# Expert-block row loads reissued from the scalar engine's DMA queue, and the second expert matmul regrouped on the tensor engine

A Trainium2 kernel in raw Bass, reviewed for correctness before it was run.

## The reference

~~~python
import numpy as np
import jax
import jax.numpy as jnp
def _softmax(x, axis=-1):
    return jax.nn.softmax(x, axis=axis)
def _gelu(x):
    return jax.nn.gelu(x, approximate=True)
def _silu(x):
    return jax.nn.silu(x)
def _sigmoid(x):
    return jax.nn.sigmoid(x)
def _layernorm(x, axis=-1, eps=1e-05):
    m = jnp.mean(x, axis=axis, keepdims=True)
    v = jnp.var(x, axis=axis, keepdims=True)
    return (x - m) / jnp.sqrt(v + eps)
def _scatter_add(tgt, idx, src, axis=0):
    return tgt.at[idx].add(src)
def _segment_sum(src, seg, n):
    return jax.ops.segment_sum(src, seg, n)
kernel_name = 'mk_early_fusion_d1_tok_img768_r4_8e5db4'
def setup_inputs(seed: int=0):
    np.random.seed(seed)
    _w = jnp.asarray
    def _rec_inputs():
        import jax
        import jax.numpy as jnp
        _rk = jax.random.key(seed)
        x = -0.000596345 + 1.00056 * jax.random.normal(jax.random.fold_in(_rk, 1), (2, 3, 64, 64), jnp.float32)
        txt = -0.000190561 + 0.886117 * jax.random.normal(jax.random.fold_in(_rk, 2), (2, 32, 192), jnp.float32)
        return (x, txt)
    x, txt = _rec_inputs()
    def _L0_tok_setup():
        import jax, jax.numpy as jnp
        import numpy as np
        B = 16
        IMG = 64
        CH = 3
        EMBED = 64
        GP = 16
        PRE = [1, 2, 4]
        N_LEVELS = 3
        FUSED = EMBED * N_LEVELS
        def hilbert_flat_indices(n):
            t = np.arange(n * n, dtype=np.int64)
            x = np.zeros(n * n, dtype=np.int64)
            y = np.zeros(n * n, dtype=np.int64)
            s = 1
            while s < n:
                rx = 1 & t // 2
                ry = 1 & (t ^ rx)
                swap = ry == 0
                flip = swap & (rx == 1)
                x = np.where(flip, s - 1 - x, x)
                y = np.where(flip, s - 1 - y, y)
                x2 = np.where(swap, y, x)
                y2 = np.where(swap, x, y)
                x, y = (x2, y2)
                x = x + s * rx
                y = y + s * ry
                t = t // 4
                s *= 2
            return y * n + x
        def _level(x, idx, W, b, p, gp):
            Bsz, C, H, _ = x.shape
            h = H // p
            t = x.reshape(Bsz, C, h, p, h, p).transpose(0, 2, 4, 3, 5, 1).reshape(Bsz, h * h, p * p * C)
            t = t[:, idx]
            t = t.reshape(Bsz, h * h // gp, gp * p * p * C)
            return t @ W.T + b
        def _interp_linear(x, n_out):
            L = x.shape[1]
            pos = (jnp.arange(n_out, dtype=jnp.float32) + 0.5) * (L / n_out) - 0.5
            pos = jnp.clip(pos, 0.0, L - 1)
            i0 = jnp.floor(pos).astype(jnp.int32)
            i1 = jnp.minimum(i0 + 1, L - 1)
            w = (pos - i0).astype(x.dtype)
            return x[:, i0] * (1.0 - w)[None, :, None] + x[:, i1] * w[None, :, None]
        key = jax.random.key(seed)
        ks = jax.random.split(key, 9)
        inp = {'x': jax.random.normal(ks[0], (B, CH, IMG, IMG), jnp.float32)}
        for i, p in enumerate(PRE):
            din = CH * p * p * GP
            inp[f'W{i}'] = jax.random.normal(ks[1 + 2 * i], (EMBED, din), jnp.float32) * din ** (-0.5)
            inp[f'b{i}'] = jax.random.normal(ks[2 + 2 * i], (EMBED,), jnp.float32) * 0.02
        inp['Wf'] = jax.random.normal(ks[7], (FUSED, FUSED), jnp.float32) * FUSED ** (-0.5)
        inp['bf'] = jax.random.normal(ks[8], (FUSED,), jnp.float32) * 0.02
        for i, p in enumerate(PRE):
            inp[f'idx{i}'] = jnp.asarray(hilbert_flat_indices(IMG // p), jnp.int32)
        return inp
    _L0_tok_all = _L0_tok_setup()
    _L0_tok_in = {k: v for k, v in _L0_tok_all.items() if k in ('W0', 'b0', 'W1', 'b1', 'W2', 'b2', 'Wf', 'bf', 'idx0', 'idx1', 'idx2')}
    del _L0_tok_all
    def _L0_attn_setup():
        import jax, jax.numpy as jnp
        import numpy as np
        DIM = 192
        NUM_HEADS = 12
        HEAD_DIM = DIM // NUM_HEADS
        HIDDEN = int(DIM * 4.0)
        EPS = 1e-08
        def layer_norm(x, w, b):
            mu = jnp.mean(x, axis=-1, keepdims=True)
            var = jnp.mean(jnp.square(x - mu), axis=-1, keepdims=True)
            return (x - mu) * jax.lax.rsqrt(var + EPS) * w + b
        def linear_attention(x, qkv_w, qkv_b, proj_w, proj_b):
            B, N, C = x.shape
            qkv = (x @ qkv_w + qkv_b).reshape(B, N, 3, NUM_HEADS, HEAD_DIM)
            qkv = qkv.transpose(2, 0, 3, 1, 4)
            q, k, v = (qkv[0], qkv[1], qkv[2])
            q = jax.nn.elu(q) + 1.0
            k = jax.nn.elu(k) + 1.0
            kv = jnp.einsum('bhsd,bhse->bhde', k, v)
            z = 1.0 / jnp.einsum('bhsd,bhd->bhs', q, k.sum(axis=-2))
            out = jnp.einsum('bhde,bhsd,bhs->bhse', kv, q, z)
            out = out.transpose(0, 2, 1, 3).reshape(B, N, C)
            return out @ proj_w + proj_b
        key = jax.random.key(seed)
        ks = jax.random.split(key, 10)
        s = 0.02
        return {'x': jax.random.normal(ks[0], (16, 1024, DIM), dtype=jnp.float32), 'qkv_w': jax.random.normal(ks[1], (DIM, 3 * DIM), dtype=jnp.float32) * s, 'qkv_b': jnp.zeros((3 * DIM,), dtype=jnp.float32), 'proj_w': jax.random.normal(ks[2], (DIM, DIM), dtype=jnp.float32) * s, 'proj_b': jnp.zeros((DIM,), dtype=jnp.float32), 'fc1_w': jax.random.normal(ks[3], (DIM, HIDDEN), dtype=jnp.float32) * s, 'fc1_b': jnp.zeros((HIDDEN,), dtype=jnp.float32), 'fc2_w': jax.random.normal(ks[4], (HIDDEN, DIM), dtype=jnp.float32) * s, 'fc2_b': jnp.zeros((DIM,), dtype=jnp.float32), 'ln1_w': jnp.ones((DIM,), dtype=jnp.float32), 'ln1_b': jnp.zeros((DIM,), dtype=jnp.float32), 'ln2_w': jnp.ones((DIM,), dtype=jnp.float32), 'ln2_b': jnp.zeros((DIM,), dtype=jnp.float32)}
    _L0_attn_all = _L0_attn_setup()
    _L0_attn_in = {k: v for k, v in _L0_attn_all.items() if k in ('qkv_w', 'qkv_b', 'proj_w', 'proj_b', 'fc1_w', 'fc1_b', 'fc2_w', 'fc2_b', 'ln1_w', 'ln1_b', 'ln2_w', 'ln2_b')}
    del _L0_attn_all
    def _L0_ffn_setup():
        import jax, jax.numpy as jnp
        import numpy as np
        E, TOPK = (32, 2)
        D, HID, BOT, OUT = (192, 512, 64, 192)
        B, S = (2, 128)
        key = jax.random.key(seed)
        ks = jax.random.split(key, 7)
        p = lambda k, shape: jax.random.normal(k, shape, dtype=jnp.float32) * 0.02
        return {'x': jax.random.normal(ks[0], (B, S, D), dtype=jnp.float32), 'gate_w': p(ks[1], (E, D)), 'W1': p(ks[2], (E, D, HID)), 'b1': jnp.zeros((E, HID), jnp.float32), 'W2': p(ks[3], (E, HID, HID)), 'b2': jnp.zeros((E, HID), jnp.float32), 'W3': p(ks[4], (E, HID, BOT)), 'b3': jnp.zeros((E, BOT), jnp.float32), 'Wl': p(ks[5], (E, BOT, OUT)), 'bl': jnp.zeros((E, OUT), jnp.float32)}
    _L0_ffn_all = _L0_ffn_setup()
    _L0_ffn_in = {k: v for k, v in _L0_ffn_all.items() if k in ('gate_w', 'W1', 'b1', 'W2', 'b2', 'W3', 'b3', 'Wl', 'bl')}
    del _L0_ffn_all
    return {'x': x, 'txt': txt, 'L0_tok_W0': _L0_tok_in['W0'], 'L0_tok_b0': _L0_tok_in['b0'], 'L0_tok_W1': _L0_tok_in['W1'], 'L0_tok_b1': _L0_tok_in['b1'], 'L0_tok_W2': _L0_tok_in['W2'], 'L0_tok_b2': _L0_tok_in['b2'], 'L0_tok_Wf': _L0_tok_in['Wf'], 'L0_tok_bf': _L0_tok_in['bf'], 'L0_tok_idx0': _L0_tok_in['idx0'], 'L0_tok_idx1': _L0_tok_in['idx1'], 'L0_tok_idx2': _L0_tok_in['idx2'], 'L0_attn_qkv_w': _L0_attn_in['qkv_w'], 'L0_attn_qkv_b': _L0_attn_in['qkv_b'], 'L0_attn_proj_w': _L0_attn_in['proj_w'], 'L0_attn_proj_b': _L0_attn_in['proj_b'], 'L0_attn_fc1_w': _L0_attn_in['fc1_w'], 'L0_attn_fc1_b': _L0_attn_in['fc1_b'], 'L0_attn_fc2_w': _L0_attn_in['fc2_w'], 'L0_attn_fc2_b': _L0_attn_in['fc2_b'], 'L0_attn_ln1_w': _L0_attn_in['ln1_w'], 'L0_attn_ln1_b': _L0_attn_in['ln1_b'], 'L0_attn_ln2_w': _L0_attn_in['ln2_w'], 'L0_attn_ln2_b': _L0_attn_in['ln2_b'], 'L0_ffn_gate_w': _L0_ffn_in['gate_w'], 'L0_ffn_W1': _L0_ffn_in['W1'], 'L0_ffn_b1': _L0_ffn_in['b1'], 'L0_ffn_W2': _L0_ffn_in['W2'], 'L0_ffn_b2': _L0_ffn_in['b2'], 'L0_ffn_W3': _L0_ffn_in['W3'], 'L0_ffn_b3': _L0_ffn_in['b3'], 'L0_ffn_Wl': _L0_ffn_in['Wl'], 'L0_ffn_bl': _L0_ffn_in['bl']}
def reference(x, txt, L0_tok_W0, L0_tok_b0, L0_tok_W1, L0_tok_b1, L0_tok_W2, L0_tok_b2, L0_tok_Wf, L0_tok_bf, L0_tok_idx0, L0_tok_idx1, L0_tok_idx2, L0_attn_qkv_w, L0_attn_qkv_b, L0_attn_proj_w, L0_attn_proj_b, L0_attn_fc1_w, L0_attn_fc1_b, L0_attn_fc2_w, L0_attn_fc2_b, L0_attn_ln1_w, L0_attn_ln1_b, L0_attn_ln2_w, L0_attn_ln2_b, L0_ffn_gate_w, L0_ffn_W1, L0_ffn_b1, L0_ffn_W2, L0_ffn_b2, L0_ffn_W3, L0_ffn_b3, L0_ffn_Wl, L0_ffn_bl):
    import jax
    import jax.numpy as jnp
    def _L0_tok_ref(x, W0, b0, W1, b1, W2, b2, Wf, bf, idx0, idx1, idx2):
        import jax, jax.numpy as jnp
        import numpy as np
        B = 16
        IMG = 64
        CH = 3
        EMBED = 64
        GP = 16
        PRE = [1, 2, 4]
        N_LEVELS = 3
        FUSED = EMBED * N_LEVELS
        def hilbert_flat_indices(n):
            t = np.arange(n * n, dtype=np.int64)
            x = np.zeros(n * n, dtype=np.int64)
            y = np.zeros(n * n, dtype=np.int64)
            s = 1
            while s < n:
                rx = 1 & t // 2
                ry = 1 & (t ^ rx)
                swap = ry == 0
                flip = swap & (rx == 1)
                x = np.where(flip, s - 1 - x, x)
                y = np.where(flip, s - 1 - y, y)
                x2 = np.where(swap, y, x)
                y2 = np.where(swap, x, y)
                x, y = (x2, y2)
                x = x + s * rx
                y = y + s * ry
                t = t // 4
                s *= 2
            return y * n + x
        def _level(x, idx, W, b, p, gp):
            Bsz, C, H, _ = x.shape
            h = H // p
            t = x.reshape(Bsz, C, h, p, h, p).transpose(0, 2, 4, 3, 5, 1).reshape(Bsz, h * h, p * p * C)
            t = t[:, idx]
            t = t.reshape(Bsz, h * h // gp, gp * p * p * C)
            return t @ W.T + b
        def _interp_linear(x, n_out):
            L = x.shape[1]
            pos = (jnp.arange(n_out, dtype=jnp.float32) + 0.5) * (L / n_out) - 0.5
            pos = jnp.clip(pos, 0.0, L - 1)
            i0 = jnp.floor(pos).astype(jnp.int32)
            i1 = jnp.minimum(i0 + 1, L - 1)
            w = (pos - i0).astype(x.dtype)
            return x[:, i0] * (1.0 - w)[None, :, None] + x[:, i1] * w[None, :, None]
        Ws = [(idx0, W0, b0, PRE[0]), (idx1, W1, b1, PRE[1]), (idx2, W2, b2, PRE[2])]
        outs = [_level(x, idx, W, b, p, GP) for idx, W, b, p in Ws]
        n_tokens = outs[0].shape[1]
        outs = [outs[0]] + [_interp_linear(o, n_tokens) for o in outs[1:]]
        y = jnp.concatenate(outs, axis=-1)
        return y @ Wf.T + bf
    def _L0_attn_ref(x, qkv_w, qkv_b, proj_w, proj_b, fc1_w, fc1_b, fc2_w, fc2_b, ln1_w, ln1_b, ln2_w, ln2_b):
        import jax, jax.numpy as jnp
        import numpy as np
        DIM = 192
        NUM_HEADS = 12
        HEAD_DIM = DIM // NUM_HEADS
        HIDDEN = int(DIM * 4.0)
        EPS = 1e-08
        def layer_norm(x, w, b):
            mu = jnp.mean(x, axis=-1, keepdims=True)
            var = jnp.mean(jnp.square(x - mu), axis=-1, keepdims=True)
            return (x - mu) * jax.lax.rsqrt(var + EPS) * w + b
        def linear_attention(x, qkv_w, qkv_b, proj_w, proj_b):
            B, N, C = x.shape
            qkv = (x @ qkv_w + qkv_b).reshape(B, N, 3, NUM_HEADS, HEAD_DIM)
            qkv = qkv.transpose(2, 0, 3, 1, 4)
            q, k, v = (qkv[0], qkv[1], qkv[2])
            q = jax.nn.elu(q) + 1.0
            k = jax.nn.elu(k) + 1.0
            kv = jnp.einsum('bhsd,bhse->bhde', k, v)
            z = 1.0 / jnp.einsum('bhsd,bhd->bhs', q, k.sum(axis=-2))
            out = jnp.einsum('bhde,bhsd,bhs->bhse', kv, q, z)
            out = out.transpose(0, 2, 1, 3).reshape(B, N, C)
            return out @ proj_w + proj_b
        y = linear_attention(layer_norm(x, ln1_w, ln1_b), qkv_w, qkv_b, proj_w, proj_b)
        x = x + y
        h = layer_norm(x, ln2_w, ln2_b)
        h = jax.nn.gelu(h @ fc1_w + fc1_b, approximate=False) @ fc2_w + fc2_b
        return x + h
    def _L0_ffn_ref(x, gate_w, W1, b1, W2, b2, W3, b3, Wl, bl):
        import jax, jax.numpy as jnp
        import numpy as np
        E, TOPK = (32, 2)
        D, HID, BOT, OUT = (192, 512, 64, 192)
        B, S = (2, 128)
        Bz, Sl, d = x.shape
        xt = x.reshape(-1, d)
        scores = jax.nn.softmax(xt @ gate_w.T, axis=-1)
        topk_w, topk_idx = jax.lax.top_k(scores, TOPK)
        topk_w = topk_w / (topk_w.sum(-1, keepdims=True) + 1e-20)
        gelu = lambda v: jax.nn.gelu(v, approximate=False)
        h = gelu(jnp.einsum('nd,edh->enh', xt, W1) + b1[:, None, :])
        h = gelu(jnp.einsum('enh,ehg->eng', h, W2) + b2[:, None, :])
        z = jnp.einsum('eng,egb->enb', h, W3) + b3[:, None, :]
        out_all = jnp.einsum('enb,ebo->eno', z, Wl) + bl[:, None, :]
        sel = jnp.take_along_axis(out_all.transpose(1, 0, 2), topk_idx[:, :, None], axis=1)
        y = (sel * topk_w[:, :, None]).sum(axis=1)
        return y.reshape(Bz, Sl, OUT)
    h = _L0_tok_ref(x, L0_tok_W0, L0_tok_b0, L0_tok_W1, L0_tok_b1, L0_tok_W2, L0_tok_b2, L0_tok_Wf, L0_tok_bf, L0_tok_idx0, L0_tok_idx1, L0_tok_idx2)
    h = jnp.concatenate([h, txt], axis=1)
    h = h + _L0_attn_ref(_layernorm(h, axis=-1), L0_attn_qkv_w, L0_attn_qkv_b, L0_attn_proj_w, L0_attn_proj_b, L0_attn_fc1_w, L0_attn_fc1_b, L0_attn_fc2_w, L0_attn_fc2_b, L0_attn_ln1_w, L0_attn_ln1_b, L0_attn_ln2_w, L0_attn_ln2_b)
    h = h + _L0_ffn_ref(_layernorm(h, axis=-1), L0_ffn_gate_w, L0_ffn_W1, L0_ffn_b1, L0_ffn_W2, L0_ffn_b2, L0_ffn_W3, L0_ffn_b3, L0_ffn_Wl, L0_ffn_bl)
    return h
_drawn_inputs = setup_inputs
def setup_inputs(seed=0):
    import zlib
    import numpy as np
    out = dict(_drawn_inputs(seed))
    spreads = {'L0_attn_qkv_b': (0.0, 0.468),
     'L0_attn_proj_b': (0.0, 0.1),
     'L0_attn_fc1_b': (0.0, 0.47),
     'L0_attn_fc2_b': (0.0, 0.1),
     'L0_attn_ln1_w': (1.0, 0.6),
     'L0_attn_ln1_b': (0.0, 0.8),
     'L0_attn_ln2_w': (1.0, 0.6),
     'L0_attn_ln2_b': (0.0, 0.8),
     'L0_ffn_b1': (0.0, 0.8),
     'L0_ffn_b2': (0.0, 0.8),
     'L0_ffn_b3': (0.0, 0.8),
     'L0_ffn_bl': (0.0, 0.8)}
    factors = {'L0_tok_b0': 4.508,
     'L0_tok_b1': 4.547,
     'L0_tok_b2': 4.082,
     'L0_attn_qkv_w': 6.664,
     'L0_attn_proj_w': 3.2,
     'L0_ffn_W1': 8.0,
     'L0_ffn_W2': 8.0,
     'L0_ffn_W3': 8.0,
     'L0_ffn_Wl': 8.0}
    for name, (base, spread) in spreads.items():
        noise = np.random.default_rng([zlib.crc32(name.encode()), seed]).standard_normal(out[name].shape)
        drawn = base * np.exp(spread * noise) if base else spread * noise
        out[name] = jnp.asarray(drawn.astype(out[name].dtype))
    for name, factor in factors.items():
        out[name] = (out[name] * factor).astype(out[name].dtype)
    return out
~~~

## The kernel before

This version passed the check below.

Parts that the change does not touch are left out, as marked.

~~~python
from contextlib import ExitStack
import concourse.bass as bass
from concourse import mybir
ALU = mybir.AluOpType
ACT = mybir.ActivationFunctionType
AX_X = mybir.AxisListType.X
F32 = mybir.dt.float32
BF16 = mybir.dt.bfloat16
I32 = mybir.dt.int32
U32 = mybir.dt.uint32
NBATCH, CH, IMG = 2, 3, 64
TXT = 32
EMB = 64
D = 192
NIMG = IMG * IMG // 16
NTOK = NIMG + TXT
HEAD = 16
HID = 768
E = 32
EHID, BOT = 512, 64
LEVELS = ((1, 5, 6), (2, 3, 24), (4, 1, 96))
TC = 96
NC = NBATCH * NTOK // TC
CPB = NTOK // TC
NT = NBATCH * NTOK
DH = D // 2
SLOTS = 128
MAXB = 2 * NT // SLOTS + E
SHARED = 11520
WBUF = 4
NUMBER, ACTIVE, SPENT, EXPERT, SLOT = range(5)
NQ = 42
GROUPS = [(4 * g, min(4, NQ - 4 * g)) for g in range(11)]
PAIRS = [(2 * i, 0 if i < 16 else 1 if i < 20 else 2) for i in range(21)]
def dram_views(a):
# ... lines 36 to 42 left out
    v["i2"] = a["L0_tok_idx2"].rearrange("(p k) -> p k", k=2)
    return v
def column(ap):
    return ap.rearrange("(n o) -> n o", o=1)
def row(ap):
    return ap.rearrange("(o n) -> o n", o=1)
def fusion_kernel(nc, a, out):
    rows = nc.dram_tensor("expert_rows", [(MAXB + 3) * SLOTS, D], F32, kind="Internal").ap()
    dv = dram_views(a)
    out_chunks = out.rearrange("b (c p) d -> (b c) p d", p=TC)
    with ExitStack() as ctx:
        def sb(name, shape, dt=F32):
            return ctx.enter_context(nc.sbuf_tensor(name, shape, dt))
        def sem(name):
            return ctx.enter_context(nc.semaphore(name))
        shared = sb("shared", [128, SHARED])
        def carver(start=0):
            at = [start]
            def carve(name, shape):
# ... lines 62 to 67 left out
                if len(shape) == 3:
                    return v.rearrange("p (a b) -> p a b", b=shape[2])
                return v.rearrange("p (a b c) -> p a b c", b=shape[2], c=shape[3]) if len(shape) == 4 else v
            return carve
        early, late, attn = carver(), carver(), carver(3 * NC * D)
        routing = carver(3 * NC * D + 6 * NT)
        bank = [ctx.enter_context(nc.psum_tensor(f"bank{i}", [128, 512], F32)) for i in range(8)]
# ... lines 75 to 125 left out
        table = sb("table", [1, 5, TC], I32); total = sb("total", [1, 3], I32); total_f = sb("total_f", [1, 2])
        ew1 = sb("ew1", [DH + 1, WBUF, 2, EHID]); ew2 = sb("ew2", [128, WBUF, 4, EHID]); ew3 = sb("ew3", [128, WBUF, 4 * BOT])
        ewl = sb("ewl", [BOT + 1, WBUF, D]); eb2 = sb("eb2", [128, WBUF, EHID])
        zero = sb("zero", [SLOTS, D])
        bx = sb("bx", [SLOTS, D]); bxT = sb("bxT", [DH + 1, 2, SLOTS]); bh1 = sb("bh1", [SLOTS, EHID]); bh1T = sb("bh1T", [128, 4, SLOTS])
        bpre = sb("bpre", [SLOTS, EHID]); bh2 = sb("bh2", [SLOTS, EHID]); bh2T = sb("bh2T", [128, 4, SLOTS])
        bw3 = sb("bw3", [128, 4 * BOT]); bzT = sb("bzT", [BOT + 1, SLOTS]); by = sb("by", [SLOTS, D])
        base = an
        picked_y = h1T[0:TC, :, 0:2 * D].rearrange("p c (k d) -> p c k d", k=2)
# ... lines 135 to 150 left out
        s_dest = sem("row_numbers_ready"); s_fact = sem("facts_ready"); s_tab = sem("tables_spread")
        s_sc = sem("tokens_scattered"); s_xl = sem("block_loaded"); s_xt = sem("block_turned"); s_xc = sem("block_x_ready")
        s_kl = sem("expert_loaded"); s_w1 = sem("block_w1_done"); s_h1 = [sem(f"block_h1_half_{g}") for g in range(2)]
        s_t1 = sem("block_h1_turned"); s_h1T = [sem(f"block_h1T_half_{g}") for g in range(2)]
# ... lines 155 to 158 left out
        s_zd = sem("zeros_stored"); s_yfree = sem("block_y_free")
        s_ew = [sem(f"expert_weights_{s}") for s in range(WBUF)]
        s_pk = sem("rows_picked"); s_o1 = sem("weighted"); s_fin = sem("out_ready"); s_zero = sem("zeros_ready"); s_out = sem("out_stored")
        s_dc = sem("vector_chain"); s_pc = sem("pool_chain"); s_ac = sem("scalar_chain"); s_ones = sem("ones_rows")
        block = ctx.enter_context(nc.Block())
        def lookup(eng, t, at, lo, hi):
            return eng.value_load(table[0:1, t, bass.ds(at, 1)], min_val=lo, max_val=hi)
        def blocks(eng):
            return eng.value_load(total[0:1, 0:1], min_val=2 * NT // SLOTS, max_val=MAXB)
        def blocks_but_one(eng):
            return eng.value_load(total[0:1, 2:3], min_val=2 * NT // SLOTS - 1, max_val=MAXB - 1)
        def chained(eng, s):
            count = [0]
            def link(ins):
                count[0] += 1
                ins.then_inc(s, 1)
                eng.wait_ge(s, count[0])
            return link
        def load_expert(sp, k, s):
            e = lookup(sp, ACTIVE, k, 0, E - 1)
            def at(name):
                return a[name][bass.ds(e, 1)]
            sp.dma_start(ew1[0:DH, s, :, :], at("L0_ffn_W1").rearrange("o (k p) h -> p (o k) h", p=DH)).then_inc(s_ew[s], 16)
            sp.dma_start(ew1[DH:DH + 1, s, 1, :], at("L0_ffn_b1")).then_inc(s_ew[s], 16)
# ... lines 183 to 189 left out
        def _(sp):
# ... lines 191 to 200 left out
            sp.wait_ge(s_zero, 1)
            sp.dma_start(rows.rearrange("(k p) d -> p k d", p=SLOTS),
                         zero[:, :].unsqueeze(1).to_broadcast([SLOTS, MAXB + 3, D])).then_inc(s_zd, 16)
            sp.wait_ge(s_sched, 1)
            rounds = sp.value_load(total[0:1, 1:2], min_val=1, max_val=E // WBUF)
            def tell_loaded(s, loads):
                sp.wait_ge(s_ew[s], loads)
                sp.nop(nofuse=True).then_inc(s_kl, 1)
            with sp.Fori(0, rounds) as i:
                for j in range(WBUF):
                    if j:
                        sp.wait_ge(s_xl, 16)
                    k = sp.snap(i * WBUF + j)
                    sp.wait_ge(s_wl, lookup(sp, SPENT, k, 1, MAXB + 1))
                    sp.nop(nofuse=True)
                    load_expert(sp, k, (j + 1) % WBUF)
                    if j:
                        tell_loaded(j, i * 112 + 112)
# ... lines 219 to 224 left out
        def _(pool):
# ... lines 226 to 263 left out
            pool.dma_start(proj_w[0:DH, :, :], a["L0_attn_proj_w"].rearrange("(k p) n -> p k n", p=DH)).then_inc(s_aw, 16)
            pool.dma_start(proj_w[DH:DH + 1, 1, :], row(a["L0_attn_proj_b"])).then_inc(s_aw, 16)
            for i, name in enumerate(("ln1_w", "ln1_b", "ln2_w", "ln2_b")):
                for k in range(2):
                    pool.dma_start(lnw[:, i, k:k + 1], column(a[f"L0_attn_{name}"][k * DH:(k + 1) * DH])).then_inc(s_aw, 16)
            pool.dma_start(fc1_w[:, :, :], a["L0_attn_fc1_w"].rearrange("(k p) n -> p k n", p=DH)).then_inc(s_aw, 16)
            pool.dma_start(fc2_w[:, :, :], a["L0_attn_fc2_w"].rearrange("(k p) n -> p k n", p=128)).then_inc(s_aw, 16)
            for k in range(6):
                pool.dma_start(fc1_b[:, k:k + 1], column(a["L0_attn_fc1_b"][k * 128:(k + 1) * 128])).then_inc(s_aw, 16)
            pool.dma_start(fc2_bc[:, :], row(a["L0_attn_fc2_b"]).to_broadcast([TC, D])).then_inc(s_aw, 16)
            pool.wait_ge(s_st, 1)
            link(pool.tensor_scalar(var_e[:, :], mv[:, :, 1], 1e-5, None, ALU.add))
            link(pool.tensor_tensor(r1[:, :], var_e[:, :], minus_half[0:TC, :], ALU.pow))
            link(pool.tensor_tensor(rt[:, :], r1[:, :], r1[:, :], ALU.mult))
            link(pool.tensor_tensor(rt[:, :], rt[:, :], mv[:, :, 1], ALU.mult))
            link(pool.tensor_scalar(rt[:, :], rt[:, :], 1e-8, None, ALU.add))
            link(pool.tensor_tensor(r2[:, :], rt[:, :], minus_half[0:TC, :], ALU.pow))
            pool.tensor_tensor(r12[:, :], r1[:, :], r2[:, :], ALU.mult).then_inc(s_r, 1)
            pool.wait_ge(s_r, 1)
            for t in (oT, xT):
                link(pool.memset(t[DH:DH + 1, 1, :], 1.0))
            link(pool.memset(bzT[BOT:BOT + 1, :], 1.0))
            link(pool.memset(bxT[DH:DH + 1, 1, :], 1.0))
            pool.memset(vt[:, :, :, DH:DH + 1], 1.0).then_inc(s_ones, 1)
            pool.wait_ge(s_st, 2)
            link(pool.tensor_scalar(var_e[:, :], mv[:, :, 1], 1e-8, None, ALU.add))
            pool.tensor_tensor(r1[:, :], var_e[:, :], minus_half[0:TC, :], ALU.pow).then_inc(s_r, 1)
            pool.wait_ge(s_aw, 16 * 21)
            for c in range(NC):
                link(pool.tensor_tensor(base[:, c, :], h[:, c, :], x2t[:, c, :], ALU.add))
                pool.tensor_tensor(base[:, c, :], base[:, c, :], fc2_bc[:, :], ALU.add).then_inc(s_base, 1)
            pool.wait_ge(s_st, 3)
            link(pool.tensor_scalar(var_e[:, :], mv[:, :, 1], 1e-5, None, ALU.add))
            pool.tensor_tensor(r1[:, :], var_e[:, :], minus_half[0:TC, :], ALU.pow).then_inc(s_r, 1)
            pool.wait_ge(s_dest, 1)
            pool.wait_ge(s_zd, 16)
            for c in range(NC):
                for k in range(2):
                    pool.indirect_dma_start(out=rows[:, :], out_offset=bass.IndirectOffsetOnAxis(ap=dest[:, c, k:k + 1], axis=0),
                                            in_=norm[:, c, :], in_offset=None).then_inc(s_sc, 16)
            pool.wait_ge(s_sc, 16 * 2 * NC)
            def load_block(b1):
                pool.dma_start(bx[:, :], rows[bass.ds(b1 * SLOTS, SLOTS), :]).then_inc(s_xl, 16)
            def store_block(b1):
                pool.wait_ge(s_by, b1 + 1)
                pool.nop(nofuse=True)
                pool.dma_start(rows[bass.ds(b1 * SLOTS, SLOTS), :], by[:, :]).then_inc(s_ys, 16)
                pool.wait_ge(s_ys, b1 * 16)
                pool.nop(nofuse=True).then_inc(s_yfree, 1)
            pool.nop(nofuse=True).then_inc(s_yfree, 1)
            pool.wait_ge(s_sched, 1)
            nb = blocks(pool)
            load_block(1)
            for b1 in (1, 2):
                pool.wait_ge(s_xt, b1)
                load_block(b1 + 1)
            with pool.Fori(1, nb) as b1:
                pool.wait_ge(s_xt, b1 + 2)
                pool.nop(nofuse=True)
                load_block(b1 + 3)
                store_block(b1)
            store_block(nb)
            for c in range(NC):
                for k in range(2):
                    pool.indirect_dma_start(out=picked_y[:, c, k, :], out_offset=None, in_=rows[:, :],
                                            in_offset=bass.IndirectOffsetOnAxis(ap=dest[:, c, k:k + 1], axis=0)
                                            ).then_inc(s_pk, 16)
        @block.vector
        def _(dve):
            link = chained(dve, s_dc)
            dve.memset(zero[:, :], 0.0).then_inc(s_zero, 1)
            dve.wait_ge(s_idx, 48)
            for (at, n), bits in zip(((0, 32), (32, 8), (40, 2)), (5, 3, 1)):
                dve.tensor_scalar(hi_i[:, at:at + n], idx[:, at:at + n], bits, None, ALU.logical_shift_right)
                last = dve.tensor_scalar(lo_i[:, at:at + n], idx[:, at:at + n], (1 << bits) - 1, None, ALU.bitwise_and)
            link(last)
            dve.tensor_copy(hi_bf[:, :], hi_i[:, :]).then_inc(s_hi, 1)
            link(dve.tensor_copy(lo_f[:, :], lo_i[:, :]))
            dve.wait_ge(s_id, 3)
            for l, (at, n) in enumerate(((0, 32), (32, 8), (40, 2))):
                w = 1 << LEVELS[l][1]
                last = dve.tensor_tensor(lo_mask[l][:, :, :], iota_lo[:, 0:w].unsqueeze(1).to_broadcast([128, n, w]),
                                         lo_f[:, at:at + n].unsqueeze(2).to_broadcast([128, n, w]), ALU.is_equal)
            link(last)
            dve.tensor_scalar(part[:, :], neg_part[:, :], -1.0, None, ALU.mult)
            dve.wait_ge(s_off, 3)
            for l, (t, n) in enumerate(((hat1, 64), (hat2, 16))):
                p = t.shape[0]
                link(dve.tensor_scalar(t[:, :, :], hat_t[0:p, :, :], n / NIMG, 0.5 * n / NIMG - 0.5, ALU.mult, ALU.add))
                dve.tensor_scalar(t[:, :, :], t[:, :, :], 0.0, float(n - 1), ALU.max, ALU.min).then_inc(s_hatp, 1)
            for i, (q, l) in enumerate(PAIRS):
                f, w = LEVELS[l][2], 1 << LEVELS[l][1]
                q0 = q - (0, 32, 40)[l]
                dve.wait_ge(s_gat, i + 1)
                tmp = picked[:, i % 2, :].rearrange("p (k f w) -> p k f w", k=2, w=w)
                link(dve.tensor_tensor(tmp, bank[6 + i % 2][:, 0:384].rearrange("p (k f w) -> p k f w", k=2, w=w),
                                       lo_mask[l][:, q0:q0 + 2, :].unsqueeze(2).to_broadcast([128, 2, f, w]), ALU.mult))
                dst = feat[l][:, :, :].rearrange("p b (k f) -> p k b f", f=f // 2)[:, q0:q0 + 2]
                src = picked[:, i % 2, :].rearrange("p (k b f w) -> p k b f w", k=2, b=2, w=w)
                dve.tensor_reduce(dst, src, AX_X, ALU.add).then_inc(s_pick, 1)
# ... lines 364 to 380 left out
            def normalise(dst, src, scale, c):
                return dve.tensor_scalar(dst[:, c, :], src[:, c, :], mv[:, c, 0:1], scale[:, c:c + 1],
                                         ALU.subtract, ALU.mult)
            def turned(first, k_lnw):
# ... lines 385 to 398 left out
            for c in range(NC):
                last = normalise(an, h, r1, c)
            link(last)
            dve.wait_ge(s_aw, 16 * 21)
            turned(0, 0)
# ... lines 404 to 460 left out
            for c in range(NC):
                last = dve.max(top[:, c, :], sc[:, c, :])
            link(last)
            for c in range(NC):
                last = dve.max_index(topi[:, c, :], top[:, c, :], sc[:, c, :])
            link(last)
            link(dve.tensor_copy(topf[:, :, :], topi[:, :, 0:2]))
            for k in range(2):
                last = dve.tensor_tensor(oneh[:, k, :, :], iota_slot[0:TC, 0:E].unsqueeze(1).to_broadcast([TC, NC, E]),
                                         topf[:, :, k:k + 1].to_broadcast([TC, NC, E]), ALU.is_equal)
            link(last)
            ins = dve.tensor_tensor(sel[:, :, :], oneh[:, 0, :, :], oneh[:, 1, :, :], ALU.add)
            ins.then_inc(s_sel, 1)
# ... lines 474 to 482 left out
            link(dve.tensor_tensor(rank[:, :, :], bank[5][0:TC, NC * E:2 * NC * E].rearrange("p (c e) -> p c e", c=NC),
                                   pre[:, 0:NC, :], ALU.add))
            link(dve.tensor_scalar(due[:, :], pre[:, NC, :], float(SLOTS - 1), None, ALU.add))
            link(dve.tensor_copy(blk_i[:, :], due[:, :]))
            link(dve.tensor_scalar(blk_i[:, :], blk_i[:, :], SLOTS.bit_length() - 1, None, ALU.logical_shift_right))
            dve.tensor_scalar(blk[:, 1, :], pre[:, NC, :], 0.0, None, ALU.is_gt)
            link(dve.tensor_copy(blk[:, 0, :], blk_i[:, :]))
# ... lines 490 to 496 left out
            link(dve.tensor_tensor(before[:, :, :], upto, blk[:, :, :], ALU.subtract))
            link(dve.tensor_scalar(row_0[:, :], before[:, 0, :], 1.0, float(SLOTS), ALU.add, ALU.mult))
            link(dve.tensor_tensor(place[:, :, :], rank[:, :, :], row_0[:, :].unsqueeze(1).to_broadcast([TC, NC, E]), ALU.add))
            for k in range(2):
# ... lines 501 to 503 left out
            dve.nop(nofuse=True).then_inc(s_dest, 1)
            link(dve.tensor_scalar(due[:, :], before[:, 1, :], float(WBUF), None, ALU.add))
            for t, (limit, count) in enumerate(((before[:, 0, :], blk[:, 1, :]), (upto[:, 1, :], ones[0:TC, 0:E]),
                                                (due[:, :], blk[:, 0, :]), (before[:, 0, :], ones[0:TC, 0:E]))):
                last = dve.scalar_tensor_tensor(out=facts[:, t, :], in0=limit, scalar=part[0:TC, 0:1], in1=count,
                                                op0=ALU.is_le, op1=ALU.mult)
            link(last)
            link(dve.tensor_reduce(fact[:, :], facts[:, :, :], AX_X, ALU.add))
            dve.tensor_scalar(fact[:, ACTIVE:ACTIVE + 1], fact[:, ACTIVE:ACTIVE + 1], float(E - 1), None, ALU.min)
# ... lines 513 to 516 left out
            link(dve.tensor_scalar(total[0:1, 2:3], total_f[0:1, 0:1], -1.0, None, ALU.add))
            link(dve.tensor_scalar(total_f[0:1, 1:2], total_f[0:1, 1:2], float(WBUF - 1), None, ALU.add))
            link(dve.tensor_copy(total[0:1, 1:2], total_f[0:1, 1:2]))
            link(dve.tensor_scalar(total[0:1, 1:2], total[0:1, 1:2], WBUF.bit_length() - 1, None, ALU.logical_shift_right))
            dve.wait_ge(s_tab, 1)
            link(dve.tensor_copy(table[0:1, 0:4, :], bank[6][0:1, 0:4 * TC].rearrange("p (t n) -> p t n", t=4)))
            link(dve.tensor_scalar(table[0:1, SLOT, :], table[0:1, NUMBER, :], WBUF - 1, None, ALU.bitwise_and))
            dve.nop(nofuse=True).then_inc(s_sched, 1)
            def copy_turned(dst, src, done):
                for g in range(2):
                    dve.tensor_copy(dst[:, 2 * g:2 * g + 2, :],
                                    src[:, g * 2 * SLOTS:(g + 1) * 2 * SLOTS].rearrange("p (k s) -> p k s", k=2)).then_inc(done[g], 1)
            def copy_h1(b1):
                dve.wait_ge(s_t1, b1)
                dve.nop(nofuse=True)
                copy_turned(bh1T, bank[2], s_h1T)
            def add_b2(b1, at):
                slot = lookup(dve, SLOT, at, 0, WBUF - 1)
                dve.wait_ge(s_w2, b1)
                dve.nop(nofuse=True)
                for g in range(2):
                    f = slice(g * EHID // 2, (g + 1) * EHID // 2)
                    dve.tensor_tensor(bpre[:, f], bank[1][:, f], eb2[:, bass.ds(slot, 1), f].rearrange("p o f -> p (o f)"),
                                      ALU.add).then_inc(s_pre[g], 1)
            def copy_h2(b1):
# ... lines 542 to 544 left out
            def add_b3(b1, at):
                e1 = lookup(dve, EXPERT, at, 1, E)
                dve.wait_ge(s_w3, b1)
                dve.nop(nofuse=True)
                dve.tensor_scalar(bzT[0:BOT, :], bank[5][0:BOT, 0:SLOTS], b3T[:, bass.ds(e1, 1)], None, ALU.add).then_inc(s_z, 1)
            nb = blocks(dve)
            copy_h1(1)
            with dve.Fori(0, nb - 1) as b:
                b1 = dve.snap(b + 1)
                add_b2(b1, b)
                copy_h2(b1)
                copy_h1(b1 + 1)
                add_b3(b1, b)
            add_b2(nb, nb - 1)
            copy_h2(nb)
            add_b3(nb, nb - 1)
            dve.wait_ge(s_pk, 16 * 2 * NC)
            for c in range(NC):
# ... lines 563 to 567 left out
        def _(act):
# ... lines 569 to 594 left out
                act.activation(t[:, :, :], t[:, :, :], ACT.Relu, scale=-1.0, bias=1.0).then_inc(s_hat, 1)
            act.wait_ge(s_wT, 1)
            act.copy(w2T[:, :, :], bank[0][0:96, :].rearrange("p (g e) -> p g e", g=8)).then_inc(s_wTc, 1)
            act.wait_ge(s_wT, 2)
            act.copy(w0T[:, :], bank[1][0:48, 0:64]).then_inc(s_wTc, 1)
            act.copy(w1T[:, :, :], bank[1][0:96, 64:192].rearrange("p (g e) -> p g e", g=2)).then_inc(s_wTc, 1)
            act.copy(wfT[:, 2, :], bank[1][0:EMB, 192:384]).then_inc(s_wTc, 1)
            act.wait_ge(s_wT, 3)
            act.copy(wfT[:, 0:2, :], bank[2][0:EMB, 0:384].rearrange("p (l d) -> p l d", l=2)).then_inc(s_wTc, 1)
            act.wait_ge(s_wT, 4)
            act.copy(gateT[:, :, :], bank[3][0:DH, 0:64].rearrange("p (k e) -> p k e", k=2)).then_inc(s_wTc, 1)
            act.copy(b3T[:, 1:E + 1], bank[3][0:BOT, 320:352]).then_inc(s_wTc, 1)
            act.wait_ge(s_fT, 1)
            act.copy(f0T[:, :], bank[0][0:48, :]).then_inc(s_fTc, 1)
            act.wait_ge(s_y, 1)
            act.wait_ge(s_tw, 16 * 10)
            act.activation(y0T[:, :], bank[2][0:EMB, :], ACT.Identity, bias=tb[:, 0:1]).then_inc(s_yc, 1)
            act.wait_ge(s_g, 1)
            act.copy(g1[:, :], bank[4][:, 0:D]).then_inc(s_gc, 1)
            act.wait_ge(s_g, 2)
            act.copy(g2[:, :], bank[5][0:32, 0:D]).then_inc(s_gc, 1)
            for i in range(4):
                act.wait_ge(s_q, i + 1)
                if i >= 2:
                    act.wait_ge(s_qc, i - 1)
                act.activation(qe[:, i % 2, :], bank[4 + i][0:DH, 0:NTOK], ACT.Exp).then_inc(s_qe, 1)
            for c in range(NC):
                act.wait_ge(s_kv, c + 1)
                if c >= 2:
                    act.wait_ge(s_kc, c - 1)
                act.activation(ke[:, c % 2, :], bank[c % 2][0:TC, 0:D], ACT.Exp).then_inc(s_vc, 1)
                act.copy(vt[:, c, :, 0:DH], bank[c % 2][0:TC, D:2 * D].rearrange("p (m e) -> p m e", m=2)).then_inc(s_ke, 1)
            for i in range(12):
                f, b = i // 2, i % 2
                act.wait_ge(s_f1, i + 1)
                act.activation(h1T[:, f, b * NTOK:(b + 1) * NTOK], bank[4 + i % 4][:, 0:NTOK], ACT.Gelu,
                               bias=fc1_b[:, f:f + 1]).then_inc(s_f1c, 1)
            act.wait_ge(s_mx, 1)
            act.activation(sc[:, :, :], sc[:, :, :], ACT.Exp).then_inc(s_ex, 1)
            act.wait_ge(s_sched, 1)
            def copy_x(b1):
                act.wait_ge(s_xt, b1)
                act.nop(nofuse=True)
                act.copy(bxT[0:DH, :, :], bank[4][0:DH, 0:2 * SLOTS].rearrange("p (k s) -> p k s", k=2)).then_inc(s_xc, 1)
            def gelu_1(b1):
                act.wait_ge(s_w1, b1)
                act.nop(nofuse=True)
                for g in range(2):
                    f = slice(g * EHID // 2, (g + 1) * EHID // 2)
                    act.activation(bh1[:, f], bank[0][:, f], ACT.Gelu).then_inc(s_h1[g], 1)
            def gelu_2(b1):
                for g in range(2):
                    f = slice(g * EHID // 2, (g + 1) * EHID // 2)
                    act.wait_ge(s_pre[g], b1)
                    act.nop(nofuse=True)
                    act.activation(bh2[:, f], bpre[:, f], ACT.Gelu).then_inc(s_h2[g], 1)
            def fetch_w3(at, fetched=True):
                slot = lookup(act, SLOT, at, 0, WBUF - 1)
                if fetched:
                    act.wait_ge(s_w3, at)
                    act.nop(nofuse=True)
                act.copy(bw3[:, :], ew3[:, bass.ds(slot, 1), :].rearrange("p o f -> p (o f)")).then_inc(s_w3c, 1)
            def copy_y(b1):
                act.wait_ge(s_wl, b1 + 1)
                act.nop(nofuse=True)
                act.wait_ge(s_yfree, b1)
                act.nop(nofuse=True)
                act.copy(by[:, :], bank[6][0:SLOTS, 0:D]).then_inc(s_by, 1)
            act.nop(nofuse=True).then_inc(s_by, 1)
            nb = blocks(act)
            copy_x(1)
            gelu_1(1)
            fetch_w3(0, fetched=False)
            copy_x(2)
            gelu_2(1)
            gelu_1(2)
            copy_x(3)
            fetch_w3(1)
            most = blocks_but_one(act)
            with act.Fori(1, most) as last:
                b1 = act.snap(last + 1)
                gelu_2(b1)
                gelu_1(b1 + 1)
                copy_y(last)
                copy_x(b1 + 2)
                fetch_w3(b1)
            gelu_2(nb)
            copy_y(most)
            copy_y(nb)
        @block.tensor
        def _(pe):
            pe.wait_ge(s_hi, 1)
            pe.wait_ge(s_id, 3)
            def spread(g):
                q, n = GROUPS[g]
                if g >= 2:
                    pe.wait_ge(s_hot, g - 1)
                for k in range(n):
                    ins = pe.matmul(bank[4 + g % 2][:, k * 128:(k + 1) * 128], hi_bf[:, q + k:q + k + 1].to_broadcast([128, 128]),
                                    ident_bf[:, :], start=True, stop=True)
                ins.then_inc(s_bc, 1)
            def gather(g):
                q, n = GROUPS[g]
                pe.wait_ge(s_hot, g + 1)
                if g == 0:
                    pe.wait_ge(s_x, 16)
                if g == 8:
                    pe.wait_ge(s_xr, 12)
                for k in range(0, n, 2):
                    i = (q + k) // 2
                    l = PAIRS[i][1]
                    rows = (x0, x1r, x2r)[l][:, :, :].rearrange("p f w -> p (f w)")
                    if i >= 2:
                        pe.wait_ge(s_pick, i - 1)
                    for kk in range(2):
                        ins = pe.matmul(bank[6 + i % 2][:, kk * D:(kk + 1) * D],
                                        hot[:, g % 2, (k + kk) * 128:(k + kk + 1) * 128], rows, start=True, stop=True)
                    ins.then_inc(s_gat, 1)
            def turn_weights():
                pe.wait_ge(s_tw, 16 * 10)
                for g in range(8):
                    ins = pe.transpose(bank[0][0:96, g * 64:(g + 1) * 64], w2[:, g * 96:(g + 1) * 96], ident[0:EMB, 0:EMB])
                ins.then_inc(s_wT, 1)
                pe.transpose(bank[1][0:48, 0:64], w0[:, :], ident[0:EMB, 0:EMB])
                for g in range(2):
                    pe.transpose(bank[1][0:96, 64 + g * 64:128 + g * 64], w1[:, g * 96:(g + 1) * 96], ident[0:EMB, 0:EMB])
                for k in range(2):
                    ins = pe.transpose(bank[1][0:EMB, 192 + k * 96:288 + k * 96], wf[:, k, 128:192], ident[0:DH, 0:DH])
                ins.then_inc(s_wT, 1)
                for l in range(2):
# ... lines 725 to 838 left out
            for c in range(NC):
                if c >= 2:
                    pe.wait_ge(s_h3, c - 1)
                for f in range(6):
                    ins = pe.matmul(bank[c % 2][0:TC, 0:D], h1T[:, f, c * TC:(c + 1) * TC], fc2_w[:, f, :],
                                    start=(f == 0), stop=(f == 5))
                ins.then_inc(s_f2, 1)
            turn_normed(2 * NC)
            pe.wait_ge(s_xT, 12)
            for c in range(NC):
                for k in range(2):
                    ins = pe.matmul(bank[4][0:TC, c * E:(c + 1) * E], xT[0:DH, k, c * TC:(c + 1) * TC], gateT[:, k, :],
                                    start=(k == 0), stop=(k == 1))
            ins.then_inc(s_lg, 1)
            pe.wait_ge(s_sel, 1)
            flat = sel[:, :, :].rearrange("p c e -> p (c e)")
            pe.matmul(bank[5][0:TC, 0:NC * E], ones[0:TC, 0:TC], flat, start=True, stop=True)
            pe.matmul(bank[5][0:TC, NC * E:2 * NC * E], earlier[:, :], flat, start=True, stop=True).then_inc(s_rk, 1)
            pe.wait_ge(s_fact, 1)
            for t in range(4):
                ins = pe.matmul(bank[6][0:1, t * TC:(t + 1) * TC], fact[:, t:t + 1], ident[0:TC, 0:TC], start=True, stop=True)
            ins.then_inc(s_tab, 1)
            pe.wait_ge(s_sched, 1)
            def turn_block(b1):
                pe.wait_ge(s_xl, b1 * 16)
                pe.nop(nofuse=True)
                for k in range(2):
                    ins = pe.transpose(bank[4][0:DH, k * SLOTS:(k + 1) * SLOTS], bx[:, k * DH:(k + 1) * DH], ident[:, :])
                ins.then_inc(s_xt, 1)
            def w1_block(b1, at):
                pe.wait_ge(s_xc, b1)
                pe.nop(nofuse=True)
                slot = lookup(pe, SLOT, at, 0, WBUF - 1)
                pe.wait_ge(s_kl, lookup(pe, NUMBER, at, 1, E))
                pe.nop(nofuse=True)
                for k in range(2):
                    r = DH + k
                    ins = pe.matmul(bank[0][:, :], bxT[0:r, k, :], ew1[0:r, bass.ds(slot, 1), k, :].rearrange("p o f -> p (o f)"),
                                    start=(k == 0), stop=(k == 1))
                ins.then_inc(s_w1, 1)
            def turn_hidden(b1, hidden, ready, to, done):
                for k in range(4):
                    if k % 2 == 0:
                        pe.wait_ge(ready[k // 2], b1)
                        pe.nop(nofuse=True)
                    ins = pe.transpose(to[:, k * SLOTS:(k + 1) * SLOTS], hidden[:, k * 128:(k + 1) * 128], ident[:, :])
                ins.then_inc(done, 1)
            def w2_block(b1, at):
                slot = lookup(pe, SLOT, at, 0, WBUF - 1)
                for k in range(4):
                    if k % 2 == 0:
                        pe.wait_ge(s_h1T[k // 2], b1)
                        pe.nop(nofuse=True)
                    ins = pe.matmul(bank[1][:, :], bh1T[:, k, :], ew2[:, bass.ds(slot, 1), k, :].rearrange("p o f -> p (o f)"),
                                    start=(k == 0), stop=(k == 3))
                ins.then_inc(s_w2, 1)
            def w3_block(b1):
                pe.wait_ge(s_w3c, b1)
                pe.nop(nofuse=True)
                for k in range(4):
                    if k % 2 == 0:
                        pe.wait_ge(s_h2T[k // 2], b1)
                        pe.nop(nofuse=True)
                    ins = pe.matmul(bank[5][0:BOT, 0:SLOTS], bw3[:, k * BOT:(k + 1) * BOT], bh2T[:, k, :], start=(k == 0), stop=(k == 3))
                ins.then_inc(s_w3, 1)
            def wl_block(b1, at):
                slot = lookup(pe, SLOT, at, 0, WBUF - 1)
                pe.wait_ge(s_z, b1)
                pe.nop(nofuse=True)
                pe.wait_ge(s_by, b1)
                pe.nop(nofuse=True)
                pe.matmul(bank[6][:, 0:D], bzT[:, :], ewl[:, bass.ds(slot, 1), :].rearrange("p o f -> p (o f)"),
                          start=True, stop=True).then_inc(s_wl, 1)
            pe.nop(nofuse=True).then_inc(s_wl, 1)
            nb = blocks(pe)
            turn_block(1)
            w1_block(1, 0)
            turn_block(2)
            turn_hidden(1, bh1, s_h1, bank[2], s_t1)
            w2_block(1, 0)
            def to_next_block(b1):
                w1_block(b1 + 1, b1)
                turn_hidden(b1, bh2, s_h2, bank[3], s_t2)
                turn_block(b1 + 2)
                turn_hidden(b1 + 1, bh1, s_h1, bank[2], s_t1)
                w3_block(b1)
            to_next_block(1)
            most = blocks_but_one(pe)
            with pe.Fori(1, most) as last:
                b1 = pe.snap(last + 1)
                w2_block(b1, last)
                wl_block(last, last - 1)
                to_next_block(b1)
            w2_block(nb, nb - 1)
            wl_block(most, most - 1)
            turn_hidden(nb, bh2, s_h2, bank[3], s_t2)
            w3_block(nb)
            wl_block(nb, nb - 1)
_INS = (["x", "txt"] + [f"L0_tok_{n}" for n in ("W0", "b0", "W1", "b1", "W2", "b2", "Wf", "bf", "idx0", "idx1", "idx2")]
        + [f"L0_attn_{n}" for n in ("qkv_w", "qkv_b", "proj_w", "proj_b", "fc1_w", "fc1_b", "fc2_w", "fc2_b",
                                    "ln1_w", "ln1_b", "ln2_w", "ln2_b")]
        + [f"L0_ffn_{n}" for n in ("gate_w", "W1", "b1", "W2", "b2", "W3", "b3", "Wl", "bl")])
def kernel(**inputs):
    import numpy as _np
    import concourse.bacc as _bacc
    from concourse import mybir as _mybir
    from concourse.bass_utils import run_bass_kernel_spmd as _run
    nc = _bacc.Bacc("TRN2", target_bir_lowering=False, num_devices=1)
    arrays, args = {}, {}
    for name in _INS:
        a = _np.ascontiguousarray(inputs[name])
        arrays[f"in_{name}_dram"] = a
        args[name] = nc.dram_tensor(f"in_{name}_dram", a.shape, _mybir.dt.from_np(a.dtype), kind="ExternalInput").ap()
    out = nc.dram_tensor("out_0_dram", (NBATCH, NTOK, D), F32, kind="ExternalOutput").ap()
    fusion_kernel(nc, args, out)
    r = _run(nc, [arrays], core_ids=[0])
    return r.results[0]["out_0_dram"]
~~~

## The change

The loads of token rows into `bx` move from the Pool queue to the Activation queue. They no longer share a queue with the result stores, and each is issued as soon as the previous block has been transposed. The scalar engine takes over the wait for the scattered tokens and, at the end, for the last load. On the tensor engine `w2_block` reuses the slot register that `w1_block` looked up and moves into `to_next_block`, which saves one table lookup per block.

~~~diff
--- before.py
+++ after.py
@@ -300,11 +300,8 @@
             for c in range(NC):
                 for k in range(2):
                     pool.indirect_dma_start(out=rows[:, :], out_offset=bass.IndirectOffsetOnAxis(ap=dest[:, c, k:k + 1], axis=0),
                                             in_=norm[:, c, :], in_offset=None).then_inc(s_sc, 16)
-            pool.wait_ge(s_sc, 16 * 2 * NC)
-            def load_block(b1):
-                pool.dma_start(bx[:, :], rows[bass.ds(b1 * SLOTS, SLOTS), :]).then_inc(s_xl, 16)
             def store_block(b1):
                 pool.wait_ge(s_by, b1 + 1)
                 pool.nop(nofuse=True)
                 pool.dma_start(rows[bass.ds(b1 * SLOTS, SLOTS), :], by[:, :]).then_inc(s_ys, 16)
@@ -312,16 +309,9 @@
                 pool.nop(nofuse=True).then_inc(s_yfree, 1)
             pool.nop(nofuse=True).then_inc(s_yfree, 1)
             pool.wait_ge(s_sched, 1)
             nb = blocks(pool)
-            load_block(1)
-            for b1 in (1, 2):
-                pool.wait_ge(s_xt, b1)
-                load_block(b1 + 1)
             with pool.Fori(1, nb) as b1:
-                pool.wait_ge(s_xt, b1 + 2)
-                pool.nop(nofuse=True)
-                load_block(b1 + 3)
                 store_block(b1)
             store_block(nb)
             for c in range(NC):
                 for k in range(2):
@@ -631,11 +621,14 @@
                                bias=fc1_b[:, f:f + 1]).then_inc(s_f1c, 1)
             act.wait_ge(s_mx, 1)
             act.activation(sc[:, :, :], sc[:, :, :], ACT.Exp).then_inc(s_ex, 1)
             act.wait_ge(s_sched, 1)
+            def load_block(b1):
+                act.dma_start(bx[:, :], rows[bass.ds(b1 * SLOTS, SLOTS), :]).then_inc(s_xl, 16)
             def copy_x(b1):
                 act.wait_ge(s_xt, b1)
                 act.nop(nofuse=True)
+                load_block(b1 + 1)
                 act.copy(bxT[0:DH, :, :], bank[4][0:DH, 0:2 * SLOTS].rearrange("p (k s) -> p k s", k=2)).then_inc(s_xc, 1)
             def gelu_1(b1):
                 act.wait_ge(s_w1, b1)
                 act.nop(nofuse=True)
@@ -661,8 +654,10 @@
                 act.nop(nofuse=True)
                 act.copy(by[:, :], bank[6][0:SLOTS, 0:D]).then_inc(s_by, 1)
             act.nop(nofuse=True).then_inc(s_by, 1)
             nb = blocks(act)
+            act.wait_ge(s_sc, 16 * 2 * NC)
+            load_block(1)
             copy_x(1)
             gelu_1(1)
             fetch_w3(0, fetched=False)
             copy_x(2)
@@ -680,8 +675,10 @@
                 fetch_w3(b1)
             gelu_2(nb)
             copy_y(most)
             copy_y(nb)
+            act.wait_ge(s_xl, nb * 16 + 32)
+            act.nop(nofuse=True)
         @block.tensor
         def _(pe):
             pe.wait_ge(s_hi, 1)
             pe.wait_ge(s_id, 3)
@@ -875,17 +872,17 @@
                     r = DH + k
                     ins = pe.matmul(bank[0][:, :], bxT[0:r, k, :], ew1[0:r, bass.ds(slot, 1), k, :].rearrange("p o f -> p (o f)"),
                                     start=(k == 0), stop=(k == 1))
                 ins.then_inc(s_w1, 1)
+                return slot
             def turn_hidden(b1, hidden, ready, to, done):
                 for k in range(4):
                     if k % 2 == 0:
                         pe.wait_ge(ready[k // 2], b1)
                         pe.nop(nofuse=True)
                     ins = pe.transpose(to[:, k * SLOTS:(k + 1) * SLOTS], hidden[:, k * 128:(k + 1) * 128], ident[:, :])
                 ins.then_inc(done, 1)
-            def w2_block(b1, at):
-                slot = lookup(pe, SLOT, at, 0, WBUF - 1)
+            def w2_block(b1, slot):
                 for k in range(4):
                     if k % 2 == 0:
                         pe.wait_ge(s_h1T[k // 2], b1)
                         pe.nop(nofuse=True)
@@ -911,26 +908,24 @@
                           start=True, stop=True).then_inc(s_wl, 1)
             pe.nop(nofuse=True).then_inc(s_wl, 1)
             nb = blocks(pe)
             turn_block(1)
-            w1_block(1, 0)
+            slot = w1_block(1, 0)
             turn_block(2)
             turn_hidden(1, bh1, s_h1, bank[2], s_t1)
-            w2_block(1, 0)
+            w2_block(1, slot)
             def to_next_block(b1):
-                w1_block(b1 + 1, b1)
+                slot = w1_block(b1 + 1, b1)
                 turn_hidden(b1, bh2, s_h2, bank[3], s_t2)
                 turn_block(b1 + 2)
                 turn_hidden(b1 + 1, bh1, s_h1, bank[2], s_t1)
                 w3_block(b1)
+                w2_block(b1 + 1, slot)
             to_next_block(1)
             most = blocks_but_one(pe)
             with pe.Fori(1, most) as last:
-                b1 = pe.snap(last + 1)
-                w2_block(b1, last)
                 wl_block(last, last - 1)
-                to_next_block(b1)
-            w2_block(nb, nb - 1)
+                to_next_block(pe.snap(last + 1))
             wl_block(most, most - 1)
             turn_hidden(nb, bh2, s_h2, bank[3], s_t2)
             w3_block(nb)
             wl_block(nb, nb - 1)
~~~

## The check

The check is the build for the chip, then a run in the instruction-level simulator with its race detector on. The run must end, and the outputs must be finite and agree with the reference within bounds. The ways it can end:

A. it passes
B. a data race: two accesses to the same memory (SBUF, PSUM or DRAM) that nothing orders, a PSUM bank conflict among them
C. a semaphore race: a wait that different increments can meet, or an increment or clear that is not ordered with a wait and can change what the wait sees
D. deadlock or hang: instructions wait on each other for ever, whether the build finds the cycle, the simulator stops, or the run times out
E. NaN or inf turns up in an output or on the way
F. wrong values: finite, but they differ from the reference by more than the check allows
G. a read of memory that was never written or still holds another tile's data, or an access out of bounds
H. the build refuses the kernel: no space, an operand or instruction that the hardware rules do not allow, or a check of the builder such as low-precision accumulation
I. the chip stops the program with an error

## The review, before the run

Constants: NT = 576, NC = 6 and MAXB = 41. `nb` lies in 9..41, and `rows` has 44 blocks of 128 rows.

**Load counts and bounds.** Activation issues load 1, and then `copy_x(k)` issues load k+1.
- `copy_x` runs for 1, 2 and 3. In the loop, `last` = 1..nb-2 gives `copy_x(last + 3)`, that is 4..nb+1. The loads are therefore 1..nb+2, as before.
- The largest index is 43, and 43·128 + 128 = 5632 = 44·128, which is the last legal block.
- `s_xl` ends at 16·(nb+2), exactly `nb * 16 + 32`, so the closing wait is met.
- The tensor engine turns blocks 1..nb+1, so every `s_xt` wait has its increment.

**`bx` reuse.** Load k+1 overwrites `bx` after `act.wait_ge(s_xt, b1)`. That semaphore rises on the second transpose of block k. The tensor engine reads `bx` after `pe.wait_ge(s_xl, b1 * 16)`. Only one load is in flight at a time, so increments of two loads cannot mix. SP's `wait_ge(s_xl, 16)` can only be met by load 1.

**`rows` in DRAM.** This is the place that deserves the least trust, because Pool no longer waits for its own scatters.
- Scatter before load: `act.wait_ge(s_sc, 16 * 2 * NC)` = 192, the sum of all 12 scatters.
- Zero fill before load: Pool waits `s_zd` before it issues the scatters, and Activation waits for those scatters.
- Scatter before store: `store_block(1)` waits `s_by` >= 2. The initial nop gives 1. The second increment comes from `copy_y(1)`, which is after the `s_sc` wait in Activation's program order.
- Load k before store k: the chain runs `s_xl`, `s_xt`, `s_xc`, `s_w1` and on to `s_wl` and `s_by`.
- Load b1+3 beside store b1: these are different blocks. They could overlap in time before too, and the Trainium skill's DMA page says that sharing a queue does not order two DMAs.
- Final gather: it follows `s_ys` >= 16·nb. The surplus loads nb+1 and nb+2 only read.

**Circular waits.** `turn_block(k+1)` now needs Activation to have reached `copy_x(k)`.
- Activation runs cx1, g1(1), fw3(0), cx2, g2(1), g1(2), cx3, fw3(1). Each trip is then g2(b1), g1(b1+1), copy_y(last), cx(b1+2), fw3(b1).
- The tensor engine runs tb1, w1(1), tb2, th1(1), w2(1), w1(2), th2(1), tb3, th1(2), w3(1), w2(2). Each trip is then wl, w1, th2, tb, th1, w3, w2.
- tb3 needs load 3 from cx2, which needs xt2: met. tb4 needs load 4 from cx3, which needs xt3 and `s_w1` >= 2: met.
- tb5 needs load 5 from cx4. That sits behind g2(2), g1(3) and `copy_y(1)`, which need w2(2), w1(3) and wl(1). All of these precede tb5, as does tb4. Later trips repeat the pattern.
- Pool's loop keeps only the `s_by`/`s_ys`/`s_yfree` handshake, which is unchanged.

**Tensor engine regrouping.** Old order: w3(b), then w2(b+1) at the top of the next trip, then wl(b). New order: w3(b), w2(b+1) at the end of the trip, then wl(b). The datapath sequence is identical, including the entry and the tail that dropped `w2_block(nb, nb - 1)`. The table index is the same: block b+1 uses entry b. Of the table lookups, only the NUMBER lookup falls between the slot load and its use, as in the old `w1_block`.

**PSUM bank 4.** `turn_block(b1+2)` still follows `w1_block(b1+1)`, whose `s_xc` wait means `copy_x(b1+1)` has read the bank.

**Dynamic accesses.** The tensor engine already read `ew1` at a register-held slot while SP filled other slots, and that passed the race detector. Actual addresses therefore appear to be used, and loads and stores of different `rows` blocks should not be flagged.

**Build.** A plain fp32 load with a register address is legal on a hardware descriptor queue. SP does the same in `load_expert`. 128 partitions use all 16 DMA engines. The register-valued `s_xt` wait keeps its `nofuse` nop before the DMA.

**Numerics and uninitialised reads.** The arithmetic is unchanged. Padding rows and blocks past `nb` are still zero-filled.

Chances: A 89%, B 4%, C 2%, D 2%, E 0.5%, F 1%, G 0.5%, H 1%, I 0%.

Forecast: A

## The result

The version passed the check.

## An earlier try

An earlier version of this change failed with a semaphore race:

~~~text
SemaphoreRace: The program ends on core 0 but no engine of the core is ordered after these semaphore increments. Wait for each on core 0 before the program ends (a plain Pool drain also waits for Pool's own DMAs):
  semaphore $161 block_loaded: Activation (I-1560) (incremented it to 528)
~~~

From that version to this one:

~~~diff
--- before.py
+++ after.py
@@ -670,18 +670,20 @@
                 b1 = act.snap(last + 1)
                 gelu_2(b1)
                 gelu_1(b1 + 1)
                 copy_y(last)
                 copy_x(b1 + 2)
                 fetch_w3(b1)
             gelu_2(nb)
             copy_y(most)
             copy_y(nb)
+            act.wait_ge(s_xl, nb * 16 + 32)
+            act.nop(nofuse=True)
         @block.tensor
         def _(pe):
             pe.wait_ge(s_hi, 1)
             pe.wait_ge(s_id, 3)
             def spread(g):
                 q, n = GROUPS[g]
                 if g >= 2:
                     pe.wait_ge(s_hot, g - 1)
                 for k in range(n):
~~~

## Which parts matter

Each of these was run through the same check:

- the change without its part at lines 304 to 306 (from `pool.wait_ge(s_sc, 16 * 2 * NC)`) of the kernel before: passed the check
- the change without its part at lines 638 to 665 (from `act.copy(bxT[0:DH, :, :], bank[4][0:DH, 0:2 * SLOTS].rearrange("p (k s`) of the kernel before: deadlocked ("DeadlockException: Deadlock detected! / simulate(): machine quiescent with 5 timeline(s) still parked — deadlock: /   core 0 I-1131: parked on SemWait { wait: SyncWait { sync_type: semaphore, id: 168, ant_name: Some("block_h1_turned"), wait_mode: sem_ge_imm, wait_value: Some(1), wait_reg: None }, receive_overhead_ns: 11 }")

## Why

**What the runs decide.** The full version passed. An earlier version, identical except for the closing wait on `s_xl` and the nop after it, failed as a semaphore race over `block_loaded`. That wait is therefore needed.

Activation issues load 1, and each `copy_x(k)` issues load k+1. `copy_x` runs for 1 to nb+1, so the loads are 1 to nb+2. The tensor engine's `turn_block` stops at nb+1. The increment of load nb+2 has no consumer.

The message gives 528, which is 33 loads of 16 and implies nb = 31. The largest `turn_block` wait is then 32·16 = 512. The last 16 increments had no engine ordered after them until `act.wait_ge(s_xl, nb * 16 + 32)` was added.

The old kernel also issued nb+2 loads and had no such wait, but its loads were Pool's. The message says that a plain Pool drain also waits for Pool's own DMAs. The printed code does not show that drain, but it would explain why the old kernel passed; loads on Activation do not have that cover.

**The load calls.** One run left out the part at lines 638 to 665, which holds both call sites: `load_block(b1 + 1)` in `copy_x`, and the `s_sc` wait with `load_block(1)`. It deadlocked, because nothing then issues a load.
- On the tensor engine, `turn_block(1)` comes before `turn_hidden(1, bh1, s_h1, bank[2], s_t1)`. It parks at `pe.wait_ge(s_xl, b1 * 16)`.
- On the vector engine, `copy_h1(1)` waits for `s_t1` to reach 1. That is the parked wait the message prints, so the vector engine waits for the tensor engine.
- By the code, Activation then waits for `s_xt`, SP for `s_xl` and Pool for `s_by`. This fits the five parked timelines, although only one of them is printed.

**Scatter before load.** `act.wait_ge(s_sc, 16 * 2 * NC)` is 192, the sum of all twelve scatters. Pool waits for `s_zd` before it scatters, so the zero fill is also ordered before the loads. Without this wait, load 1 could read rows that are not yet scattered (not run).

**Scatter before store.** Pool lost its own `s_sc` wait. `store_block(1)` needs `s_by` at 2, and the second increment comes from `copy_y(1)`, which is later on Activation than the `s_sc` wait. The full version passed without Pool's wait, and the run that kept the part at lines 304 to 306 passed too, so the wait was harmless but redundant.

**Reuse of `bx`.** Load k+1 follows `act.wait_ge(s_xt, b1)`, which rises with the second transpose of block k. The tensor engine reads only after `s_xl` reaches 16k. One load is in flight at a time. Issuing the load before the `s_xt` wait could overwrite `bx` before the tensor engine has finished reading it (not run).

**Circular waits.** Load 5 is issued in `copy_x(4)`, behind `gelu_2(2)`, `gelu_1(3)` and `copy_y(1)`. These need w2(2), w1(3) and wl(1), all of which precede `turn_block(5)` on the tensor engine. Placing `w2_block(b1 + 1, slot)` at the end of `to_next_block` keeps the old order: w3(b), w2(b+1), wl(b).

**The slot register.** `w1_block(b1 + 1, b1)` looks up entry b1. The old `w2_block` for the same block used the same entry. No printed line rewrites the table after `s_sched`.

**Not settled.** No run isolates the tensor engine part, the `s_sc` wait on Activation, or the order of load and `s_xt` wait. Those rest on reading the code and on the pass as a whole.

## On a chip

The simulator's pass leaves open whether the move to Activation's queue saves any time on a chip; nothing shown measures that. On the early partial increments of a hardware descriptor queue, the Trainium skill's DMA page says that only the full 16 means the data has landed; by the code, one load is in flight at a time and every wait on `s_xl` is for a multiple of 16, so partial counts of two loads cannot mix.

## The review in hindsight

The forecast was right. The deciding steps were the trip count, "The loads are therefore 1..nb+2, as before", and the trace of tb3, tb4 and tb5 against Activation's program order.

There is one real gap. Of the closing wait the review says only that "`s_xl` ends at 16·(nb+2), exactly `nb * 16 + 32`, so the closing wait is met." It checks that the wait can be satisfied but not that it is required. The review's own counts held the answer: loads run to nb+2 and the tensor engine turns only to nb+1, so the last load has no other consumer. The earlier try failed on exactly that.

The review's reading that Pool's `s_sc` wait was no longer needed is borne out by the full version, which passed without it; the run that kept it passed too.

## What to carry to other kernels

When a DMA moves from Pool to another engine's queue, look for increments that no engine waits for by the end of the program. The check's message says that a plain Pool drain also waits for Pool's own DMAs, and here Activation's load needed an explicit wait. Count prefetches against consumers: a pipeline that loads past its last block leaves an increment that none of its consumers waits for. When the wait that guarded the old issuer is dropped, find the chain that still orders that engine's later writes.
